# A change to a kernel

A Trainium2 kernel in raw Bass. Each change is traced through the code before it is run; then its result is given, and at the end why.

## The inputs

The reference program's inputs, by name, type and shape:

~~~text
x: float32 [6250, 32]
src: int32 [100000]
dst: int32 [100000]
edge_attr3_2x32: float32 [100000, 2, 32]
edge_attr_2: float32 [100000, 2]
edge_attr_3: float32 [100000, 3]
L0_gnn_W1a: float32 [32, 64]
L0_gnn_b1a: float32 [64]
L0_gnn_W2a: float32 [64, 64]
L0_gnn_b2a: float32 [64]
L0_gnn_W1b: float32 [64, 64]
L0_gnn_b1b: float32 [64]
L0_gnn_W2b: float32 [64, 32]
L0_gnn_b2b: float32 [32]
L1_gnn_W1: float32 [32, 32]
L1_gnn_b1: float32 [32]
L1_gnn_W2s: float32 [32, 64]
L1_gnn_b2s: float32 [64]
L1_gnn_W2d: float32 [32, 64]
L1_gnn_b2d: float32 [64]
L1_gnn_attn: float32 [1, 2, 32]
L2_gnn_weight: float32 [4, 4, 32, 32]
L3_gnn_stn1_w: float32 [125, 1, 64]
L3_gnn_stn1_b: float32 [64]
L3_gnn_stn2_w: float32 [125, 64, 64]
L3_gnn_stn2_b: float32 [64]
L3_gnn_stn3_w: float32 [64, 64]
L3_gnn_stn3_b: float32 [64]
L3_gnn_stn4_w: float32 [64, 3]
L3_gnn_stn4_b: float32 [3]
L3_gnn_conv_w: float32 [125, 32, 32]
L3_gnn_conv_b: float32 [32]
~~~

## The kernel

This version passes the check below. Parts that the changes do not touch are left out, as marked.

~~~python
from contextlib import ExitStack, contextmanager
import concourse.bass as bass
import concourse.mybir as mybir
import numpy as np
F32 = mybir.dt.float32
BF16 = mybir.dt.bfloat16
I32 = mybir.dt.int32
ALU = mybir.AluOpType
ACT = mybir.ActivationFunctionType
AX = mybir.AxisListType
N, E, P = 6250, 100000, 125
NJ, NE = N // P, E // P
LO = 128
HI = -(-N // LO)
# ... lines 15 to 21 stand in the diff
    def sem(self, name):
        s = self.nc.alloc_semaphore(name=f"{name}_{self.nc.next_id()}")
        self.made.append(s)
        return s
@contextmanager
def phase(nc):
    ph = Phase(nc)
    with ExitStack() as ctx:
        ph.ctx = ctx
        yield ph
    nc.clear_and_free_semaphores(ph.made)
    nc.all_engine_barrier()
class Chain:
    def __init__(self, eng, sem):
        self.eng, self.sem, self.base, self.n = eng, sem, 0, 0
    def after(self, ins):
        ins.then_inc(self.sem, 1)
        self.n += 1
        self.eng.wait_ge(self.sem, self.base + self.n)
    def enter(self, i, steps):
        self.start, self.steps = self.base + self.n, steps
        self.base, self.n = self.start + i * steps, 0
    def leave(self, count):
        assert self.n == self.steps, (self.n, self.steps)
        self.base, self.n = self.start + count * self.steps, 0
def sb(k, ph, name, shape, dt=F32):
    ctx = ph.ctx if ph is not None else k.ctx
    return ctx.enter_context(k.nc.sbuf_tensor(f"{name}_{k.nc.next_id()}", shape, dt))
def pb(k, ph, name, shape, dt=F32):
    return ph.ctx.enter_context(k.nc.psum_tensor(f"{name}_{k.nc.next_id()}", shape, dt))
def dram(k, name, shape, dt=F32):
    return k.nc.dram_tensor(f"{name}_{k.nc.next_id()}", shape, dt).ap()
SPLIT = 112
def dma2(eng, out, in_, sem):
    eng.dma_start(out[0:SPLIT], in_[0:SPLIT]).then_inc(sem, 16)
    eng.dma_start(out[SPLIT:P], in_[SPLIT:P]).then_inc(sem, 16)
def edges(ap):
    return ap[0:E].rearrange("(p t) f -> p t f", t=NE)
def nodes(ap):
    return ap[0:N].rearrange("(p j) f -> p j f", j=NJ)
# ... lines 62 to 65 left out
def window(ap, offset, dims):
    return bass.AP(ap.tensor, ap.offset + offset, [list(ap.ap[0]), *[list(d) for d in dims]])
def last(ap, n):
    return ap.unsqueeze(len(ap.shape)).broadcast_to([*ap.shape, n])
def constants_phase(k, weights):
# ... lines 71 to 74 left out
    k.before = sb(k, None, "before", [128, 128])
# ... lines 76 to 78 left out
    with phase(nc) as ph:
# ... lines 80 to 82 left out
        made, own, loaded = ph.sem("made"), ph.sem("own"), ph.sem("loaded")
        with nc.Block() as block:
            @block.gpsimd
            def _(pool):
                nc.gpsimd.iota(col_i[:], pattern=[[1, 128]], base=0, channel_multiplier=0)
                nc.gpsimd.iota(diff_i[:], pattern=[[1, 128]], base=0, channel_multiplier=-1).then_inc(made, 1)
            @block.sync
            def _(sp):
                for n, a in weights.items():
                    to = k.w[n][:]
                    if len(a.shape) == 3:
                        to = to.rearrange("p (a b) -> p a b", a=a.shape[1])
                    sp.dma_start(to, a).then_inc(loaded, 16)
                sp.wait_ge(loaded, 16 * len(weights))
            @block.vector
            def _(dve):
                c = Chain(dve, own)
                dve.wait_ge(made, 1)
# ... lines 101 to 107 left out
GT = 8
# ... lines 109 to 113 left out
def sort_edges(k, key_dram, width, fill):
    nc = k.nc
    rows = dram(k, "sorted_rows", [E, width])
# ... lines 117 to 121 left out
        base = sb(k, scope, "base", [LO, HI])
# ... lines 123 to 133 left out
def load_keys_phase(k, key_dram, fill, hi, lo, row):
    nc = k.nc
    with phase(nc) as ph:
        key_i, half = sb(k, ph, "key_i", [P, NE], I32), sb(k, ph, "half", [P, 2, NE], I32)
        parts = [sb(k, ph, "part", [P, NE, f], dt) for _, f, dt, _ in fill]
        loaded, numbered, own = ph.sem("loaded"), ph.sem("numbered"), ph.sem("own")
        loads = 1 + sum(src is not None for src, *_ in fill)
        with nc.Block() as block:
            @block.sync
            def _(sp):
                sp.dma_start(key_i[:], key_dram.rearrange("(p t) -> p t", t=NE)).then_inc(loaded, 16)
                for part, (src, f, _, _) in zip(parts, fill):
                    if src is not None:
                        sp.dma_start(part[:], src.rearrange("(p t) f -> p t f", t=NE)).then_inc(loaded, 16)
# ... lines 148 to 172 left out
def count_phase(k, hi, lo, is_lo, is_hi, count_s):
    nc = k.nc
    with phase(nc) as ph:
        zero16 = sb(k, ph, "zero16", [P, LO], BF16)
        count_p = pb(k, ph, "count_p", [LO, HI])
        zeroed, hot, counted = ph.sem("zeroed"), ph.sem("hot"), ph.sem("counted")
# ... lines 179 to 200 left out
def prefix_phase(k, count_s, base, first_of, count_of):
    nc = k.nc
    with phase(nc) as ph:
        below_p, total_p = pb(k, ph, "below_p", [LO, HI]), pb(k, ph, "total_p", [LO, HI])
        turned_p = pb(k, ph, "turned_p", [HI, 2, LO])
        total_s, upto = sb(k, ph, "total_s", [LO, HI]), sb(k, ph, "upto", [LO, HI])
        turned = sb(k, ph, "turned", [HI, 2, LO])
        summed, own, turns, copied, stored = (ph.sem(n) for n in ("summed", "own", "turns", "copied", "stored"))
        with nc.Block() as block:
            @block.tensor
            def _(pe):
# ... lines 212 to 215 left out
                nc.tensor.transpose(turned_p[:, 1, :], count_s[:], k.ident[:]).then_inc(turns, 1)
            @block.vector
            def _(dve):
# ... lines 219 to 225 left out
                dve.wait_ge(turns, 1)
                dve.tensor_copy(turned[:], turned_p[:]).then_inc(copied, 1)
            @block.sync
            def _(sp):
                sp.wait_ge(copied, 1)
                sp.dma_start(first_of, turned[:, 0, :]).then_inc(stored, 16)
                sp.dma_start(count_of, turned[:, 1, :]).then_inc(stored, 16)
                sp.wait_ge(stored, 32)
def place_phase(k, hi, lo, is_lo, is_hi, base, row, rows, width):
    nc = k.nc
    half = GT // 2
    pairs = NE // GT // 2
    with phase(nc) as ph:
# ... lines 239 to 250 left out
        hot, turned, copied, matched, masked, begun, moved, snapped, ranked, own, placed, seen = (ph.sem(n) for n in names)
        scattered = [ph.sem("scattered0"), ph.sem("scattered1")]
        with nc.Block() as block:
            @block.vector
            def _(dve):
# ... lines 256 to 258 left out
                with dve.Fori(0, pairs) as i:
                    c.enter(i, 4)
                    for b in range(2):
# ... lines 262 to 273 left out
                        dve.tensor_copy(row_now[b][:], row[:, bass.ds(g * GT, GT), :]).then_inc(placed, 1)
                    c.leave(pairs)
            @block.scalar
            def _(act):
                with act.Fori(0, pairs) as i:
                    for b in range(2):
                        g = i * 2 + b
                        act.wait_ge(turned, g + 1)
                        act.wait_ge(ranked, g)
                        nc.scalar.copy(lo_t16[:], turned_p[:, :, 0:P]).then_inc(copied, 1)
                        nc.scalar.copy(lo_t[:], turned_p[:, :, 0:P]).then_inc(copied, 1)
                        act.wait_ge(moved, g + 1)
                        nc.scalar.copy(next_s[b][:], next_p[:]).then_inc(snapped, 1)
            @block.tensor
            def _(pe):
                pe.wait_ge(begun, 1)
                with pe.Fori(0, pairs) as i:
                    for b in range(2):
                        g = i * 2 + b
                        pe.wait_ge(hot, g + 1)
                        pe.wait_ge(copied, g * 2)
                        for t in range(GT):
                            m = nc.tensor.transpose(turned_p[:, t, 0:P], is_lo[:, b, t, :], k.ident16[0:P, 0:P])
                        m.then_inc(turned, 1)
# ... lines 298 to 303 left out
                        m.then_inc(moved, 1)
                        pe.wait_ge(copied, g * 2 + 1)
                        pe.wait_ge(masked, g * 2)
                        for h in range(2):
                            for t in range(half):
                                one = lo_t16[:, h * half + t, :]
                                m = nc.tensor.matmul(match_p[h][:, t, :], one, one, start=True, stop=True)
                            m.then_inc(matched, 1)
                        pe.wait_ge(copied, g * 2 + 2)
# ... lines 313 to 320 left out
            def _(pool):
                with pool.Fori(0, pairs) as i:
                    for b in range(2):
                        pool.wait_ge(placed, i * 2 + b + 1)
                        pool.sem_inc(seen, 1)
# ... lines 326 to 333 left out
def make_order(k, rows, first_of, count_of, width, take):
# ... lines 335 to 339 left out
    o.first = sb(k, None, "first", [P, NJ], I32)
    o.degree = sb(k, None, "degree", [P, NJ])
    o.head = sb(k, None, "head", [P, 1], I32)
    o.kept = [sb(k, None, "kept", [P, NE, f], dt) for _, f, dt in take]
    carry_d = dram(k, "carry", [P, 1])
    with phase(nc) as ph:
# ... lines 346 to 348 left out
        first, t1, t2, some = (sb(k, ph, n, [P, NJ]) for n in ("first", "t1", "t2", "some"))
        q_i = sb(k, ph, "q_i", [P, NJ], I32)
        loaded, own, ready, stored, spread = (ph.sem(n) for n in ("loaded", "own", "ready", "stored", "spread"))
        with nc.Block() as block:
            @block.sync
            def _(sp):
                dma2(sp, row[:], edges(rows), loaded)
                sp.dma_start(first[:], first_of.rearrange("h l -> (h l)")[0:N].rearrange("(p j) -> p j", j=NJ)).then_inc(loaded, 16)
                sp.dma_start(o.degree[:], count_of.rearrange("h l -> (h l)")[0:N].rearrange("(p j) -> p j", j=NJ)).then_inc(loaded, 16)
                sp.wait_ge(ready, 1)
                sp.dma_start(key[1:P, 0:1], edges(rows)[0:P - 1, NE - 1, 0:1],
                             allow_slow_non_contiguous=True).then_inc(loaded, 16)
                sp.wait_ge(ready, 2)
                sp.dma_start(carry_d, pass_on[:]).then_inc(stored, 16)
                sp.wait_ge(stored, 16)
# ... lines 364 to 366 left out
            def _(dve):
                c = Chain(dve, own)
                dve.memset(key[:, 0:1], -1.0).then_inc(ready, 1)
# ... lines 370 to 374 left out
                dve.tensor_tensor(pass_on[:], pass_on[:], o.same[:, 0:1], ALU.mult).then_inc(ready, 1)
# ... lines 376 to 397 left out
def edge_pass(k, o, T, tables, streams, F, work, steps, out=None, keep=None, extra=(), exp_of=None):
    nc = k.nc
    pairs = NE // T // 2
    state = sb(k, None, "state", [P, max(F, 1)]) if F else None
    with phase(nc) as ph:
        got = [[sb(k, ph, "got", [P, T, w]) for _ in range(2)] for _, _, w in tables]
        read = [[sb(k, ph, "read", [P, T, w]) for _ in range(2)] for _, w in streams]
        res = [sb(k, ph, "res", [P, T, F]) for _ in range(2)] if F else None
        idx = [[sb(k, ph, "idx", [P, T], I32) for _ in range(2)] for _ in tables]
        tmp = [sb(k, ph, "tmp", [P, T, *shape]) for shape in extra]
        indexed, seen, own, done, exped = (ph.sem(n) for n in ("indexed", "seen", "own", "done", "exped"))
        gathered, loaded, stored, used = ([ph.sem(f"{n}{b}") for b in range(2)] for n in ("gathered", "loaded", "stored", "used"))
        to_exp = ph.sem("to_exp")
        stores = 32 * (bool(out is not None) + bool(keep))
        with nc.Block() as block:
            if tables:
                @block.gpsimd
                def _(pool):
                    with pool.Fori(0, pairs) as i:
                        for b in range(2):
                            g = i * 2 + b
                            pool.wait_ge(used[b], i)
                            if keep:
                                pool.wait_ge(stored[b], i * stores)
                            for n, (_, index, _) in enumerate(tables):
                                pool.tensor_copy(idx[n][b][:], index(bass.ds(g * T, T))).then_inc(indexed, 1)
                            pool.wait_ge(indexed, (g + 1) * len(tables))
                            pool.sem_inc(seen, 1)
# ... lines 426 to 440 left out
            def _(dve):
# ... lines 442 to 444 left out
                with dve.Fori(0, pairs) as i:
                    c.enter(i, 2 * (steps + (2 if F else 0)))
                    for b in range(2):
                        if tables:
                            dve.wait_ge(gathered[b], (i + 1) * (16 * T * len(tables)))
                        if streams:
                            dve.wait_ge(loaded[b], (i + 1) * (32 * len(streams)))
                        if out is not None:
                            dve.wait_ge(stored[b], i * stores)
                        at = bass.ds((i * 2 + b) * T, T)
                        src = work(dve, c, at, [x[b] for x in got], [x[b] for x in read], tmp,
                                   res[b] if F else None, (to_exp, exped, i * 2 + b + 1))
                        if F:
# ... lines 458 to 461 left out
                            dve.tensor_copy(state[:], res[b][:, T - 1, :]).then_inc(own, 1)
# ... lines 463 to 468 left out
            def _(act):
                if exp_of is None and not stores:
                    return
                with act.Fori(0, pairs) as i:
                    for b in range(2):
                        g = i * 2 + b
                        if exp_of is not None:
                            act.wait_ge(to_exp, g + 1)
                            nc.scalar.activation(tmp[exp_of][:], tmp[exp_of][:], ACT.Exp).then_inc(exped, 1)
                        if keep:
                            act.wait_ge(gathered[b], (i + 1) * (16 * T * len(tables)))
# ... lines 480 to 483 left out
                if stores:
                    for b in range(2):
                        act.wait_ge(stored[b], pairs * stores)
    return state
def carry_phase(k, o, state, F, rows, op=ALU.add, zero=0.0):
    nc = k.nc
    table = dram(k, "carried", [P + 1, F])
    with phase(nc) as ph:
# ... lines 492 to 496 left out
        own, turned, back, ready, stored = (ph.sem(n) for n in ("own", "turned", "back", "ready", "stored"))
        with nc.Block() as block:
            @block.tensor
            def _(pe):
                nc.tensor.transpose(state_p[:], state[:], k.ident[0:P, 0:P]).then_inc(turned, 1)
# ... lines 502 to 504 left out
            def _(dve):
# ... lines 506 to 511 left out
                dve.wait_ge(turned, 1)
# ... lines 513 to 516 left out
                dve.tensor_copy(total[:], back_p[:]).then_inc(ready, 1)
            @block.sync
            def _(sp):
                sp.wait_ge(own, 1)
                sp.dma_start(table[0:1, :], nothing[:]).then_inc(stored, 16)
                sp.dma_start(rows[E:E + 1, :], nothing[:]).then_inc(stored, 16)
                sp.wait_ge(ready, 1)
                sp.dma_start(table[1:P + 1, :], total[:]).then_inc(stored, 16)
                sp.wait_ge(stored, 48)
    return table
def collect_phase(k, o, rows, table, F, dest, op=ALU.add):
    nc = k.nc
    with phase(nc) as ph:
        carried = sb(k, ph, "carried", [P, NJ, F])
        gathered, own = ph.sem("gathered"), ph.sem("own")
        with nc.Block() as block:
            @block.gpsimd
            def _(pool):
                for dst, src, index in ((dest, rows, o.end), (carried, table, o.crossed)):
                    for j in range(NJ):
                        pool.indirect_dma_start(
                            out=dst[:, j, :], out_offset=None, in_=src,
                            in_offset=bass.IndirectOffsetOnAxis(ap=index[:, j:j + 1], axis=0)).then_inc(gathered, 16)
            @block.vector
            def _(dve):
                dve.wait_ge(gathered, 32 * NJ)
                dve.tensor_tensor(dest[:], dest[:], carried[:], op).then_inc(own, 1)
def scatter_nodes_phase(k, o, src, F):
    nc = k.nc
    spread, table = dram(k, "spread", [E, F]), dram(k, "node_rows", [N, F])
    head = sb(k, None, "head_row", [P, F])
    cols = 3200 // F if F in (32, 64) else 800
    with phase(nc) as ph:
        zeros = sb(k, ph, "zeros", [P, cols, F])
        zeroed = ph.sem("zeroed")
        cleared, stored, scattered = ph.sem("cleared"), ph.sem("stored"), ph.sem("scattered")
        pieces = NE // cols
        with nc.Block() as block:
# ... lines 555 to 563 left out
            def _(act):
                act.dma_start(nodes(table), src[:]).then_inc(stored, 16)
                act.wait_ge(stored, 16)
            @block.gpsimd
            def _(pool):
                pool.wait_ge(cleared, 32 * pieces)
                for j in range(NJ):
                    pool.indirect_dma_start(
                        out=spread, out_offset=bass.IndirectOffsetOnAxis(ap=o.first[:, j:j + 1], axis=0),
                        in_=src[:, j, :], in_offset=None, bounds_check=E - 1, oob_is_err=False).then_inc(scattered, 16)
                pool.wait_ge(stored, 16)
                pool.indirect_dma_start(out=head[:], out_offset=None, in_=table,
                                        in_offset=bass.IndirectOffsetOnAxis(ap=o.head[:], axis=0)).then_inc(scattered, 16)
                pool.wait_ge(scattered, 16 * (NJ + 1))
    return spread, head, table
def store_nodes_phase(k, src, F):
    nc = k.nc
    table = dram(k, "node_rows", [N, F])
    with phase(nc) as ph:
        stored = ph.sem("stored")
        with nc.Block() as block:
            @block.sync
            def _(sp):
                sp.dma_start(nodes(table), src[:]).then_inc(stored, 16)
                sp.wait_ge(stored, 16)
    return table
JG = 5
def dense_phase(k, src, K, weight, C, dest, bias=None, relu=False):
    nc = k.nc
    pairs = NJ // JG // 2
    with phase(nc) as ph:
        now = [sb(k, ph, "now", [P, JG, K]) for _ in range(2)]
        turned = [sb(k, ph, "turned", [K, JG, P]) for _ in range(2)]
        turned_p = [pb(k, ph, f"turned_p{b}", [K, JG, 128]) for b in range(2)]
        made_p = [pb(k, ph, f"made_p{b}", [P, JG, C]) for b in range(2)]
        taken, seen, flipped, copied, made, out = (ph.sem(n) for n in ("taken", "seen", "flipped", "copied", "made", "out"))
        with nc.Block() as block:
            @block.vector
            def _(dve):
                with dve.Fori(0, pairs) as i:
                    for b in range(2):
                        g = i * 2 + b
                        dve.wait_ge(copied, i * 2)
                        dve.tensor_copy(now[b][:], src[:, bass.ds(g * JG, JG), :]).then_inc(taken, 1)
                        dve.wait_ge(made, g + 1)
                        o = dest[:, bass.ds(g * JG, JG), :]
                        if relu:
                            dve.tensor_scalar(o, made_p[b][:], 0.0, None, ALU.max).then_inc(out, 1)
                        else:
                            dve.tensor_copy(o, made_p[b][:]).then_inc(out, 1)
            @block.tensor
            def _(pe):
                with pe.Fori(0, pairs) as i:
                    for b in range(2):
                        g = i * 2 + b
                        pe.wait_ge(taken, g + 1)
                        pe.sem_inc(seen, 1)
                        for j in range(JG):
                            m = nc.tensor.transpose(turned_p[b][:, j, 0:P], now[b][:, j, :], k.ident[0:P, 0:P])
                        m.then_inc(flipped, 1)
                        pe.wait_ge(copied, g + 1)
# ... lines 625 to 629 left out
                        m.then_inc(made, 1)
            @block.scalar
            def _(act):
                with act.Fori(0, pairs) as i:
                    for b in range(2):
                        act.wait_ge(flipped, i * 2 + b + 1)
                        nc.scalar.copy(turned[b][:], turned_p[b][:, :, 0:P]).then_inc(copied, 1)
def norm_phase(k, x, dest):
    nc = k.nc
    with phase(nc) as ph:
        mean, var, root = (sb(k, ph, n, [P, NJ]) for n in ("mean", "var", "root"))
        cent, sq = sb(k, ph, "cent", [P, NJ, D_IN]), sb(k, ph, "sq", [P, NJ, D_IN])
        own, ready, rooted = ph.sem("own"), ph.sem("ready"), ph.sem("rooted")
        with nc.Block() as block:
            @block.vector
            def _(dve):
# ... lines 646 to 651 left out
                dve.tensor_scalar(var[:], var[:], 1.0 / D_IN, 1e-5, ALU.mult, ALU.add).then_inc(ready, 1)
# ... lines 653 to 657 left out
            def _(act):
                act.wait_ge(ready, 1)
                nc.scalar.activation(root[:], var[:], ACT.Sqrt).then_inc(rooted, 1)
def load_phase(k, dest, src):
    with phase(k.nc) as ph:
        loaded = ph.sem("loaded")
        with k.nc.Block() as block:
            @block.sync
            def _(sp):
                sp.dma_start(dest, src).then_inc(loaded, 16)
                sp.wait_ge(loaded, 16)
def dve_phase(k, body):
    nc = k.nc
    with phase(nc) as ph:
        own = ph.sem("own")
        with nc.Block() as block:
            @block.vector
            def _(dve):
                body(dve, Chain(dve, own), ph)
def elu_phase(k, v, C, bias=None, degree=None):
    nc = k.nc
    with phase(nc) as ph:
        low, d = sb(k, ph, "low", [P, NJ, C]), sb(k, ph, "d", [P, NJ])
        own, ready, exped = ph.sem("own"), ph.sem("ready"), ph.sem("exped")
        with nc.Block() as block:
            @block.vector
            def _(dve):
                c = Chain(dve, own)
                mean_and_bias(dve, c, v, C, bias, degree, d)
                dve.tensor_scalar(low[:], v[:], 0.0, None, ALU.min).then_inc(ready, 1)
                dve.wait_ge(exped, 1)
                c.after(dve.tensor_scalar(v[:], v[:], 0.0, -1.0, ALU.max, ALU.add))
                dve.tensor_tensor(v[:], v[:], low[:], ALU.add)
            @block.scalar
            def _(act):
                act.wait_ge(ready, 1)
                nc.scalar.activation(low[:], low[:], ACT.Exp).then_inc(exped, 1)
def mean_and_bias(dve, c, v, C, bias, degree, d):
    if degree is not None:
        c.after(dve.tensor_scalar(d[:], degree[:], 1.0, None, ALU.max))
        c.after(dve.reciprocal(d[:], d[:]))
# ... lines 699 to 749 stand in the diff
                        evacuate(dve, 0, i, b, dve.tensor_copy)
            @block.scalar
            def _(act):
                if mine[1]:
                    with act.Fori(0, NJ // 2) as i:
                        for b in range(2):
                            evacuate(act, 1, i, b, nc.scalar.copy)
            @block.tensor
            def _(pe):
                with pe.Fori(0, NJ // 2) as i:
                    for b in range(2):
                        g = i * 2 + b
                        pe.wait_ge(taken, g + 1)
# ... lines 763 to 793 stand in the diff
    rows = dram(k, "rows", [E + 1, F])
    state = sb(k, None, "state", [P, F])
    dest = sb(k, None, "segment", [P, NJ, F])
    with phase(nc) as ph:
        run, flags = sb(k, ph, "run", [P, NE, F]), sb(k, ph, "flags", [P, NE])
        own, done, stored = ph.sem("own"), ph.sem("done"), ph.sem("stored")
        with nc.Block() as block:
            @block.vector
            def _(dve):
                c = Chain(dve, own)
                if op == ALU.max:
                    c.after(dve.tensor_scalar(flags[:], o.same[:], BIG, -BIG, ALU.mult, ALU.add))
# ... lines 806 to 811 left out
                dve.tensor_copy(state[:], run[:, NE - 1, :]).then_inc(done, 1)
            @block.sync
            def _(sp):
                sp.wait_ge(done, 1)
                dma2(sp, edges(rows), run[:], stored)
                sp.wait_ge(stored, 32)
    table = carry_phase(k, o, state, F, rows, op, zero)
    collect_phase(k, o, rows, table, F, dest, op)
    return dest
def expand_phase(k, o, src, F, dest):
    nc = k.nc
    spread, head, _ = scatter_nodes_phase(k, o, src, F)
    with phase(nc) as ph:
        loaded, own = ph.sem("loaded"), ph.sem("own")
        first = sb(k, ph, "first", [P, NE, F])
        with nc.Block() as block:
            @block.sync
            def _(sp):
                dma2(sp, first[:], edges(spread), loaded)
# ... lines 831 to 837 left out
def layer(k):
    outer = k.ctx
    with ExitStack() as ctx:
        k.ctx = ctx
        yield
    k.ctx = outer
def add_phase(k, dest, other):
    def body(dve, c, ph):
        dve.tensor_tensor(dest[:], dest[:], other[:], ALU.add)
    dve_phase(k, body)
def aggregate(k, o, table, index, F, dest):
    rows = dram(k, "rows", [E + 1, F])
    def work(dve, c, at, got, read, tmp, res, exp):
        return got[0]
    state = edge_pass(k, o, 50, [(table, index, F)], [], F, work, 0, out=rows)
# ... lines 853 to 870 left out
def attention_layer(k, o, x, w, r_feat):
    with layer(k):
# ... lines 873 to 877 left out
        with layer(k):
# ... lines 879 to 883 left out
            T = 50
# ... lines 885 to 899 left out
        with phase(nc) as ph:
            own, exped = ph.sem("own"), ph.sem("exped")
# ... lines 902 to 914 left out
        dve_phase(k, divide)
        def messages(dve, c, at, got, read, tmp, res, exp):
            m, red, both = tmp
# ... lines 918 to 920 left out
            c.after(dve.tensor_tensor(m[:], read[0][:], got[0][:], ALU.mult))
            c.after(dve.tensor_tensor(m[:].rearrange("p t (h f) -> p t h f", h=HEADS),
                                      m[:].rearrange("p t (h f) -> p t h f", h=HEADS),
                                      last(alpha[:, at, :], D_IN), ALU.mult))
            c.after(dve.tensor_reduce(heads, v, AX.X, ALU.max))
            dve.tensor_tensor(v, v, last(heads, D_IN), ALU.subtract).then_inc(to_exp, 1)
            dve.wait_ge(exped, n)
            c.after(dve.tensor_reduce(heads, v, AX.X, ALU.add))
            c.after(dve.reciprocal(red[:], red[:]))
            c.after(dve.tensor_tensor(v, v, last(heads, D_IN), ALU.mult))
            c.after(dve.tensor_tensor(both[:], m[:, :, 0:D_IN], m[:, :, D_IN:], ALU.add))
            return both
        rows = dram(k, "rows", [E + 1, D_IN])
        state = edge_pass(k, o, 50, [(r_feat, column_of(o.kept[1]), D_HID)], [(en_rows, D_HID)], D_IN, messages, 7,
                          out=rows, extra=[[D_HID], [HEADS], [D_IN]], exp_of=0)
        collect_phase(k, o, rows, carry_phase(k, o, state, D_IN, rows), D_IN, y)
        add_phase(k, h, y)
        dense_phase(k, h, D_IN, w["W1"][:], D_IN, y, w["b1"][:])
        add_phase(k, x, y)
def floor_clipped(dve, c, pos, clipped, q_i, top):
    c.after(dve.tensor_scalar(clipped, pos, 0.0, float(top), ALU.max, ALU.min))
    c.after(dve.tensor_copy(q_i[0], clipped))
    c.after(dve.tensor_copy(q_i[1], q_i[0]))
    c.after(dve.tensor_tensor(q_i[2], q_i[1], clipped, ALU.is_gt))
    c.after(dve.tensor_tensor(clipped, q_i[1], q_i[2], ALU.subtract))
def tent_layer(k, o, x, w):
# ... lines 947 to 954 stand in the diff
            pos, cell, q, g = (sb(k, ph, n, [P, NE, 2]) for n in ("pos", "cell", "q", "g"))
            q_i = sb(k, ph, "q_i", [P, NE, 2], I32)
            tents = [sb(k, ph, "tent", [P, NE, 2]) for _ in range(2)]
            flat = sb(k, ph, "flat", [P, NE])
            c.after(dve.tensor_scalar(pos[:], uv[:], 1.0, 1.5, ALU.add, ALU.mult))
            floor_clipped(dve, c, pos[:], cell[:], (q_i[:], q[:], g[:]), 2.5)
            for n in range(2):
                c.after(dve.tensor_scalar(q[:], cell[:], 2.0 / 3.0, -1.0 + n * 2.0 / 3.0, ALU.mult, ALU.add))
                c.after(dve.tensor_tensor(q[:], uv[:], q[:], ALU.subtract))
                c.after(dve.scalar_tensor_tensor(g[:], q[:], -1.0, q[:], ALU.mult, ALU.max))
                c.after(dve.tensor_scalar(g[:], g[:], -1.5, 1.0, ALU.mult, ALU.add))
                c.after(dve.tensor_scalar(tents[n][:], g[:], 0.0, None, ALU.max))
            for a in range(2):
# ... lines 968 to 975 stand in the diff
        def work(dve, c, at, got, read, tmp, res, exp):
            v = got[0][:].rearrange("p t (c f) -> p t c f", c=4)
            c.after(dve.tensor_tensor(v, v, last(weights[:, at, :], D_IN), ALU.mult))
            c.after(dve.tensor_reduce(tmp[0][:], got[0][:].rearrange("p t (c f) -> p t f c", c=4), AX.X, ALU.add))
            return tmp[0]
        state = edge_pass(k, o, 50, [(table, lambda at: index[:, at], 4 * D_IN)], [], D_IN, work, 2, out=rows, extra=[[D_IN]])
        collect_phase(k, o, rows, carry_phase(k, o, state, D_IN, rows), D_IN, y)
        add_phase(k, x, y)
def spline_basis(k, pseudo, whole, frac, rest):
    def body(dve, c, ph):
        q, g = sb(k, ph, "q", [P, NE, 3]), sb(k, ph, "g", [P, NE, 3])
        q_i = sb(k, ph, "q_i", [P, NE, 3], I32)
        c.after(dve.tensor_scalar(frac[:], pseudo[:], 4.0, None, ALU.mult))
        floor_clipped(dve, c, frac[:], whole[:], (q_i[:], q[:], g[:]), 3)
# ... lines 990 to 1044 stand in the diff
            def work(dve, c, at, got, read, tmp, res, exp):
                u, u1, pair, full = tmp
                five = k.column[0:P, 0:5].unsqueeze(1).unsqueeze(1).broadcast_to([P, T, 3, 5])
                under = k.column_less[0:P, 0:5].unsqueeze(1).unsqueeze(1).broadcast_to([P, T, 3, 5])
                dve.tensor_tensor(u[:], five, last(whole[:, at, :], 5), ALU.is_equal)
                c.after(dve.tensor_tensor(u1[:], under, last(whole[:, at, :], 5), ALU.is_equal))
                dve.tensor_tensor(u[:], u[:], last(rest[:, at, :], 5), ALU.mult)
                c.after(dve.tensor_tensor(u1[:], u1[:], last(frac[:, at, :], 5), ALU.mult))
                c.after(dve.tensor_tensor(u[:], u[:], u1[:], ALU.add))
                c.after(dve.tensor_tensor(pair[:], last(u[:, :, 0, :], 5),
                                          u[:, :, 1, :].unsqueeze(2).broadcast_to([P, T, 5, 5]), ALU.mult))
                c.after(dve.tensor_tensor(full[:], last(pair[:].rearrange("p t a b -> p t (a b)"), 5),
                                          u[:, :, 2, :].unsqueeze(2).broadcast_to([P, T, 25, 5]), ALU.mult))
                return full[:].rearrange("p t a b -> p t (a b)")
            state = edge_pass(k, o, T, [], [], K3, work, 5, out=rows, extra=[[3, 5], [3, 5], [5, 5], [25, 5]])
# ... lines 1060 to 1073 stand in the diff
            here, there = sb(k, None, "here", [P, NE, 3]), sb(k, None, "there", [P, NE, 3])
            dense_phase(k, v, D_HID, w["stn3_w"][:], D_HID, u, w["stn3_b"][:])
            elu_phase(k, u, D_HID)
            dense_phase(k, u, D_HID, w["stn4_w"][:], 3, t, w["stn4_b"][:])
            expand_phase(k, o, t, 3, here)
            table = store_nodes_phase(k, t, 3)
            def take(dve, c, at, got, read, tmp, res, exp):
                c.after(dve.tensor_copy(there[:, at, :], got[0][:]))
            edge_pass(k, o, 50, [(table, column_of(o.kept[0]), 3)], [], 0, take, 1)
            def shift(dve, c, ph):
                c.after(dve.tensor_tensor(pseudo[:], pseudo[:], there[:], ALU.add))
# ... lines 1085 to 1092 stand in the diff
        dve_phase(k, finish)
def program(nc, x, src, dst, edge_attr3_2x32, edge_attr_2, edge_attr_3, W1a, b1a, W2a, b2a, W1b, b1b, W2b, b2b,
            W1, b1, W2s, b2s, W2d, b2d, attn, tent_w, stn1_w, stn1_b, stn2_w, stn2_b, stn3_w, stn3_b,
            stn4_w, stn4_b, conv_w, conv_b, out, layers=4):
    k = Scope(None)
    k.nc = nc
    with ExitStack() as ctx:
        k.ctx = ctx
        as_row = lambda v: v.unsqueeze(0)
        weights = {
            "W1a": W1a, "b1a": as_row(b1a), "W2a": W2a, "b2a": as_row(b2a), "W1b": W1b, "b1b": as_row(b1b),
            "W2b": W2b, "b2b": as_row(b2b), "W1": W1, "b1": as_row(b1), "W2s": W2s, "b2s": as_row(b2s),
            "W2d": W2d, "b2d": as_row(b2d), "attn": across(attn.rearrange("a h f -> (a h f)"), P),
            "tent_w": tent_w.rearrange("a b i o -> i (a b) o"), "stn1_w": stn1_w.rearrange("k a o -> k (a o)"),
# ... lines 1107 to 1110 left out
        constants_phase(k, weights)
        k.stn2_w, k.conv_w = stn2_w.rearrange("k i o -> i k o"), conv_w.rearrange("k i o -> i k o")
        xs = sb(k, None, "xs", [P, NJ, D_IN])
        with phase(nc) as ph:
            loaded = ph.sem("loaded")
            with nc.Block() as block:
                @block.sync
                def _(sp):
                    dma2(sp, xs[:], nodes(x), loaded)
                    sp.wait_ge(loaded, 32)
        one = lambda v: v.rearrange("(e a) -> e a", a=1)
        by_dst = sort_edges(k, dst, 4, [(one(dst), 1, I32, 0), (one(src), 1, I32, 1), (None, 1, I32, 2)])
        with layer(k):
            o = make_order(k, *by_dst, 4, [(1, 1, I32), (2, 1, I32)])
# ... lines 1125 to 1135 left out
        with phase(nc) as ph:
            stored = ph.sem("stored")
            with nc.Block() as block:
                @block.sync
                def _(sp):
                    dma2(sp, nodes(out), xs[:], stored)
                    sp.wait_ge(stored, 32)
# ... lines 1143 to 1162 left out
~~~

## The check

Each version is built for the chip and then run in the instruction-level simulator with its race detector on. The run must end, and the outputs must be finite and agree with the reference within bounds. A version can fail by a data race, a semaphore race, a deadlock, NaN or inf, wrong values, a read of memory that it has not written, or a refusal by the build. The simulator fills memory that was never written with NaN and refuses most reads of bytes that still belong to an earlier tile.

## Change 1, to the kernel above

~~~diff
--- before.py
+++ after.py
@@ -15,7 +15,7 @@
 BIG = 1.0e30
 FAR = 4 * E
 D_IN, D_HID, HEADS = 32, 64, 2
-K3, CELLS = 125, 16
+K3 = 125
 class Phase:
     def __init__(self, nc):
         self.nc, self.made = nc, []
@@ -699,51 +699,50 @@
         c.after(dve.tensor_tensor(v[:], v[:], last(d[:], C), ALU.mult))
     if bias is not None:
         c.after(dve.tensor_tensor(v[:], v[:], mid(bias, NJ), ALU.add))
-def table_phase(k, src, K, weight, C, planes, side, R, table):
+def table_phase(k, src, K, weight, C, rows, side, paired, table):
     nc = k.nc
     cells = side - 1
-    width, span = R * side * C, cells * 2 * C
-    parts, per_plane = planes * side // R, side // R
-    banks = 5
-    rows = nodes(table.rearrange("(n c) f -> n (c f)", c=planes * cells * cells))
+    floats = cells * rows * 2 * C if paired else rows * side * C
+    if paired:
+        most = 512 // (side * C)
+        sizes = [min(most, rows - r) * side * C for r in range(0, rows, most)]
+    else:
+        sizes = [500] * (floats // 500)
+    starts = [sum(sizes[:q]) for q in range(len(sizes))]
+    parts, banks = len(sizes), 6
+    flat = nodes(table.rearrange("(n c) f -> n (c f)", n=N))
     with phase(nc) as ph:
         now = [sb(k, ph, "now", [P, K]) for _ in range(2)]
         turned = [sb(k, ph, "turned", [K, P]) for _ in range(2)]
-        turns = 2 if planes == 1 else 1
-        z = [sb(k, ph, "z", [P, side * span]) for _ in range(turns * planes)]
+        z = [sb(k, ph, "z", [P, floats]) for _ in range(2)]
         turned_p = pb(k, ph, "turned_p", [K, 128])
-        made_p = [pb(k, ph, f"made_p{n}", [P, width]) for n in range(banks)]
-        taken, seen, flipped, copied, made = (ph.sem(n) for n in ("taken", "seen", "flipped", "copied", "made"))
-        stored = [ph.sem("stored") for _ in z]
-        ready = ph.sem("ready")
+        made_p = [pb(k, ph, f"made_p{n}", [P, 512]) for n in range(banks)]
+        taken, seen, ready, flipped, copied, made = (
+            ph.sem(n) for n in ("taken", "seen", "ready", "flipped", "copied", "made"))
+        stored = [ph.sem("stored0"), ph.sem("stored1")]
         out = [ph.sem("out0"), ph.sem("out1")]
         mine = [[q for q in range(parts) if q % 2 == e] for e in range(2)]
         per = [len(m) for m in mine]
-        stores = 2 * 32
-        def moved(upto):
-            return [sum(q < upto for q in m) for m in mine]
+        stores = 32
         with nc.Block() as block:
             def evacuate(eng, e, i, b, copy):
                 g = i * 2 + b
-                for n, q in enumerate(mine[e]):
-                    slot = (b % turns) * planes + q // per_plane
-                    if n == 0 or q // per_plane != mine[e][n - 1] // per_plane:
-                        eng.wait_ge(stored[slot], (i if turns == 2 else g) * stores)
+                eng.wait_ge(stored[b], i * stores)
+                for q in mine[e]:
                     eng.wait_ge(made, g * parts + q + 1)
-                    r = q % per_plane * R
-                    to = z[slot][:, r * span:(r + R) * span]
-                    if R == 1:
-                        to, of = to.rearrange("p (c f) -> p c f", c=cells), window(made_p[q % banks][:], 0, [(C, cells), (1, 2 * C)])
+                    if paired:
+                        r, n = starts[q] // (side * C), sizes[q] // (side * C)
+                        to = window(z[b][:], r * 2 * C, [(rows * 2 * C, cells), (2 * C, n), (1, 2 * C)])
+                        of = window(made_p[q % banks][:], 0, [(C, cells), (side * C, n), (1, 2 * C)])
                     else:
-                        to = to.rearrange("p (r c f) -> p r c f", r=R, c=cells)
-                        of = window(made_p[q % banks][:], 0, [(side * C, R), (C, cells), (1, 2 * C)])
+                        to, of = z[b][:, starts[q]:starts[q] + sizes[q]], made_p[q % banks][:, 0:sizes[q]]
                     copy(to, of).then_inc(out[e], 1)
             @block.vector
             def _(dve):
                 with dve.Fori(0, NJ // 2) as i:
                     for b in range(2):
                         g = i * 2 + b
-                        dve.wait_ge(made, g * parts)
+                        dve.wait_ge(flipped, g)
                         dve.tensor_copy(now[b][:], src[:, bass.ds(g, 1), :].rearrange("p a k -> p (a k)")).then_inc(taken, 1)
                         dve.wait_ge(flipped, g + 1)
                         dve.tensor_copy(turned[b][:], turned_p[:, 0:P]).then_inc(copied, 1)
@@ -763,31 +762,27 @@
                         pe.sem_inc(seen, 1)
                         nc.tensor.transpose(turned_p[:, 0:P], now[b][:], k.ident[0:P, 0:P]).then_inc(flipped, 1)
                         pe.wait_ge(copied, g + 1)
-                        for e in range(2):
-                            pe.wait_ge(out[e], g * per[e])
                         for q in range(parts):
+                            if q < 2 and mine[q]:
+                                pe.wait_ge(out[q], g * per[q])
                             if q >= banks:
                                 e = (q - banks) % 2
-                                pe.wait_ge(out[e], g * per[e] + moved(q - banks + 1)[e])
-                            nc.tensor.matmul(made_p[q % banks][:], turned[b][:], weight[:, q * width:(q + 1) * width],
+                                pe.wait_ge(out[e], g * per[e] + mine[e].index(q - banks) + 1)
+                            nc.tensor.matmul(made_p[q % banks][:, 0:sizes[q]], turned[b][:],
+                                             weight[:, starts[q]:starts[q] + sizes[q]],
                                              start=True, stop=True).then_inc(made, 1)
             @block.sync
             def _(sp):
                 with sp.Fori(0, NJ // 2) as i:
                     for b in range(2):
                         g = i * 2 + b
-                        for a in range(planes):
-                            for e in range(2):
-                                sp.wait_ge(out[e], g * per[e] + moved((a + 1) * per_plane)[e])
+                        for e in range(2):
+                            if mine[e]:
+                                sp.wait_ge(out[e], (g + 1) * per[e])
                                 sp.sem_inc(ready, 1)
-                            dest = rows[:, bass.ds(g, 1), a * cells * cells * 4 * C:(a + 1) * cells * cells * 4 * C]
-                            dest = dest.rearrange("p a (c b f) -> p (a c) b f", b=2, f=2 * C)
-                            for lower in range(2):
-                                slot = (b % turns) * planes + a
-                                of = z[slot][:, lower * span:(lower + cells) * span].rearrange("p (c f) -> p c f", f=2 * C)
-                                dma2(sp, dest[:, :, lower, :], of, stored[slot])
+                        dma2(sp, flat[:, bass.ds(g, 1), :].rearrange("p a f -> p (a f)"), z[b][:], stored[b])
                 for slot in stored:
-                    sp.wait_ge(slot, NJ // turns * stores)
+                    sp.wait_ge(slot, NJ // 2 * stores)
 def segment_phase(k, o, v, F, op):
     nc = k.nc
     zero = -BIG if op == ALU.max else 0.0
@@ -947,8 +942,8 @@
     with layer(k):
         h, y = sb(k, None, "h", [P, NJ, D_IN]), sb(k, None, "y", [P, NJ, D_IN])
         norm_phase(k, x, h)
-        table = dram(k, "patches", [N * 9, 4 * D_IN])
-        table_phase(k, h, D_IN, w["tent_w"], D_IN, 1, 4, 4, table)
+        table = dram(k, "patches", [N * 12, 2 * D_IN])
+        table_phase(k, h, D_IN, w["tent_w"], D_IN, 4, 4, True, table)
         weights, index = sb(k, None, "weights", [P, NE, 4]), sb(k, None, "index", [P, NE], I32)
         uv = o.kept[1]
         def basis(dve, c, ph):
@@ -968,8 +963,8 @@
                 for b in range(2):
                     dve.tensor_tensor(weights[:, :, 2 * a + b], tents[a][:, :, 0], tents[b][:, :, 1], ALU.mult)
             c.after(dve.tensor_copy(flat[:], o.kept[0][:, :, 0]))
-            c.after(dve.scalar_tensor_tensor(flat[:], flat[:], 3.0, cell[:, :, 0], ALU.mult, ALU.add))
             c.after(dve.scalar_tensor_tensor(flat[:], flat[:], 3.0, cell[:, :, 1], ALU.mult, ALU.add))
+            c.after(dve.scalar_tensor_tensor(flat[:], flat[:], 4.0, cell[:, :, 0], ALU.mult, ALU.add))
             dve.tensor_copy(index[:], flat[:])
         dve_phase(k, basis)
         rows = dram(k, "rows", [E + 1, D_IN])
@@ -990,55 +985,79 @@
         c.after(dve.tensor_tensor(frac[:], frac[:], whole[:], ALU.subtract))
         dve.tensor_scalar(rest[:], frac[:], -1.0, 1.0, ALU.mult, ALU.add)
     dve_phase(k, body)
-def corner_weights(k, o, whole, frac, rest, weights, index):
-    def body(dve, c, ph):
-        pair, flat = sb(k, ph, "pair", [P, NE, 4]), sb(k, ph, "flat", [P, NE])
-        side = (rest, frac)
-        for b in range(2):
-            for d in range(2):
-                m = dve.tensor_tensor(pair[:, :, 2 * b + d], side[b][:, :, 1], side[d][:, :, 2], ALU.mult)
-        c.after(m)
-        for a in range(2):
-            dve.tensor_tensor(weights[:, :, 4 * a:4 * a + 4], pair[:], last(side[a][:, :, 0], 4), ALU.mult)
-        c.after(dve.tensor_copy(flat[:], o.kept[0][:, :, 0]))
-        for scale, d in ((5.0, 0), (4.0, 1), (4.0, 2)):
-            c.after(dve.scalar_tensor_tensor(flat[:], flat[:], scale, whole[:, :, d], ALU.mult, ALU.add))
-        dve.tensor_copy(index[0][:], flat[:])
-        dve.tensor_scalar(index[1][:], flat[:], float(CELLS), None, ALU.add)
-    dve_phase(k, body)
-def spline_conv(k, o, h, K, weight, C, whole, frac, rest, dest, T):
-    table = dram(k, "corners", [N * 5 * CELLS, 4 * C])
+SPAN = 7
+def spline_conv(k, o, h, K, weight, C, paired, pseudo, dest, T):
+    unit, gathers = (2 * C, 1) if paired else (C, 2)
+    per_node = 4 * 25 if paired else K3
+    table = dram(k, "corners", [N * per_node, unit])
     with layer(k):
         loaded_weight = sb(k, None, "conv_weight", [K, K3 * C])
         load_phase(k, loaded_weight[:].rearrange("p (a b) -> p a b", a=K3), weight)
-        table_phase(k, h, K, loaded_weight, C, 5, 5, 1, table)
+        if paired:
+            plain, loaded_weight = loaded_weight, sb(k, None, "turned_weight", [K, K3 * C])
+            def permute(dve, c, ph):
+                dve.tensor_copy(loaded_weight[:].rearrange("p (s g q) -> p g s q", s=5, g=5),
+                                plain[:].rearrange("p (g s q) -> p g s q", s=5, g=5))
+            dve_phase(k, permute)
+        table_phase(k, h, K, loaded_weight, C, 25, 5, paired, table)
     with layer(k):
-        weights = sb(k, None, "weights", [P, NE, 8])
-        index = [sb(k, None, "index", [P, NE], I32) for _ in range(2)]
-        corner_weights(k, o, whole, frac, rest, weights, index)
+        index = [sb(k, None, "index", [P, NE], I32) for _ in range(gathers)]
+        weight_rows = dram(k, "corner_weights", [E, 8])
+        with layer(k):
+            weights = sb(k, None, "weights", [P, NE, 8])
+            whole, frac, rest = (sb(k, None, n, [P, NE, 3]) for n in ("whole", "frac", "rest"))
+            spline_basis(k, pseudo, whole, frac, rest)
+            def corners(dve, c, ph):
+                pair, flat = sb(k, ph, "pair", [P, NE, 4]), sb(k, ph, "flat", [P, NE])
+                side = (rest, frac)
+                for b in range(2):
+                    for d in range(2):
+                        m = dve.tensor_tensor(pair[:, :, 2 * b + d], side[b][:, :, 1], side[d][:, :, 2], ALU.mult)
+                c.after(m)
+                for a in range(2):
+                    dve.tensor_tensor(weights[:, :, 4 * a:4 * a + 4], pair[:], last(side[a][:, :, 0], 4), ALU.mult)
+                c.after(dve.tensor_copy(flat[:], o.kept[0][:, :, 0]))
+                for scale, d in ((4.0, 2), (5.0, 1), (5.0, 0)) if paired else ((5.0, 0), (5.0, 1), (5.0, 2)):
+                    c.after(dve.scalar_tensor_tensor(flat[:], flat[:], scale, whole[:, :, d], ALU.mult, ALU.add))
+                for a in range(gathers):
+                    dve.tensor_scalar(index[a][:], flat[:], 25.0 * a, None, ALU.add)
+            dve_phase(k, corners)
+            load_phase(k, edges(weight_rows), weights[:])
         rows = dram(k, "rows", [E + 1, C])
         def work(dve, c, at, got, read, tmp, res, exp):
             for a in range(2):
-                v = got[a][:].rearrange("p t (c f) -> p t c f", c=4)
-                m = dve.tensor_tensor(v, v, last(weights[:, at, 4 * a:4 * a + 4], C), ALU.mult)
+                for b in range(2):
+                    g = got[0 if paired else a]
+                    first = b * 5 + a if paired else b * 5
+                    v = window(g[:], first * unit, [(SPAN * unit, T), (C, 2), (1, C)])
+                    of = last(read[0][:, :, 4 * a + 2 * b:4 * a + 2 * b + 2], C)
+                    m = dve.tensor_tensor(v, v, of, ALU.mult)
+            c.after(m)
+            def corner(a, b, d):
+                first = b * 5 + a if paired else b * 5
+                return window(got[0 if paired else a][:], first * unit + d * C, [(SPAN * unit, T), (1, C)])
+            for a in range(2):
+                for b in range(2):
+                    m = dve.tensor_tensor(corner(a, b, 0), corner(a, b, 0), corner(a, b, 1), ALU.add)
             c.after(m)
             for a in range(2):
-                m = dve.tensor_reduce(tmp[a][:], got[a][:].rearrange("p t (c f) -> p t f c", c=4), AX.X, ALU.add)
+                m = dve.tensor_tensor(corner(a, 0, 0), corner(a, 0, 0), corner(a, 1, 0), ALU.add)
             c.after(m)
-            c.after(dve.tensor_tensor(tmp[0][:], tmp[0][:], tmp[1][:], ALU.add))
-            return tmp[0]
-        tables = [(table, lambda at: index[0][:, at], 4 * C), (table, lambda at: index[1][:, at], 4 * C)]
-        state = edge_pass(k, o, T, tables, [], C, work, 3, out=rows, extra=[[C], [C]])
+            c.after(dve.tensor_tensor(corner(0, 0, 0), corner(0, 0, 0), corner(1, 0, 0), ALU.add))
+            first = got[0][:]
+            return first[:, :, 0:C]
+        tables = [(table, lambda at, a=a: index[a][:, at], SPAN * unit) for a in range(gathers)]
+        state = edge_pass(k, o, T, tables, [(weight_rows, 8)], C, work, 4, out=rows)
         collect_phase(k, o, rows, carry_phase(k, o, state, C, rows), C, dest)
 def spline_layer(k, o, x, w):
     with layer(k):
         h, y = sb(k, None, "h", [P, NJ, D_IN]), sb(k, None, "y", [P, NJ, D_IN])
         v = sb(k, None, "v", [P, NJ, D_HID])
-        whole, frac, rest = (sb(k, None, n, [P, NE, 3]) for n in ("whole", "frac", "rest"))
         pseudo = o.kept[2]
         norm_phase(k, x, h)
-        spline_basis(k, pseudo, whole, frac, rest)
         with layer(k):
+            whole, frac, rest = (sb(k, None, n, [P, NE, 3]) for n in ("whole", "frac", "rest"))
+            spline_basis(k, pseudo, whole, frac, rest)
             sums = sb(k, None, "sums", [P, NJ, K3])
             rows = dram(k, "rows", [E + 1, K3])
             T = 25
@@ -1060,14 +1079,7 @@
             collect_phase(k, o, rows, carry_phase(k, o, state, K3, rows), K3, sums)
             dense_phase(k, sums, K3, w["stn1_w"][:], D_HID, v)
         elu_phase(k, v, D_HID, w["stn1_b"][0:P], o.degree)
-        with layer(k):
-            half = sb(k, None, "half", [P, 2, NJ, D_IN])
-            for n in range(2):
-                spline_conv(k, o, v, D_HID, k.stn2_w[:, :, n * D_IN:(n + 1) * D_IN], D_IN, whole, frac, rest,
-                            half[:, n], 20)
-            def join(dve, c, ph):
-                dve.tensor_copy(v[:].rearrange("p j (n f) -> p n j f", n=2), half[:])
-            dve_phase(k, join)
+        spline_conv(k, o, v, D_HID, k.stn2_w, D_HID, False, pseudo, v, 16)
         elu_phase(k, v, D_HID, w["stn2_b"][0:P], o.degree)
         with layer(k):
             u, t = sb(k, None, "u", [P, NJ, D_HID]), sb(k, None, "t", [P, NJ, 3])
@@ -1085,8 +1097,7 @@
                 c.after(dve.tensor_tensor(pseudo[:], pseudo[:], here[:], ALU.subtract))
                 dve.tensor_scalar(pseudo[:], pseudo[:], 0.0, 1.0, ALU.max, ALU.min)
             dve_phase(k, shift)
-        spline_basis(k, pseudo, whole, frac, rest)
-        spline_conv(k, o, h, D_IN, k.conv_w, D_IN, whole, frac, rest, y, 20)
+        spline_conv(k, o, h, D_IN, k.conv_w, D_IN, True, pseudo, y, 20)
         def finish(dve, c, ph):
             mean_and_bias(dve, c, y, D_IN, w["conv_b"][0:P], o.degree, sb(k, ph, "d", [P, NJ]))
             dve.tensor_tensor(x[:], x[:], y[:], ALU.add)
~~~

### Trace

**1. The diff, hunk by hunk.**
- `CELLS` goes.
- `table_phase`: `z` becomes two buffers of `floats`; six `made_p` of `[P, 512]`; `stored` and `out` waits rewritten; DVE waits on `flipped` instead of `made`; one `dma2` per node column.
- `tent_layer`: table `[N * 12, 2 * D_IN]`, index order changed.
- `spline_conv`: tables `[N*125, C]` or `[N*100, 2C]`, a `permute`, weights through DRAM `corner_weights`, gathers of `SPAN * unit`, sums in place in `got`.
- `spline_layer`: `whole/frac/rest` shortened in life; one 64-wide call at T=16 replaces two halves; the last call is paired at T=20.

**2. Sizes in table_phase.** Tent: side*C=128, `most`=4, `sizes`=[512], parts=1, floats=3*4*64=768=12*64. Unpaired: floats=25*5*64=8000, 16 pieces of 500, equal to 125*64. Paired spline: side*C=160, `most`=3, eight pieces of 480 and one of 160, sum 4000=K3*32; floats=4*25*64=6400=100*64. Every matmul is at most 512 fp32, one bank. Six full banks plus `turned_p` make seven of the eight. The tent call already allocated 512-float tensors after `turned_p`.

**3. Bank reuse.** Piece q uses bank q%6, and 6 is even, so bank parity is piece parity. At q=6, g=0, PE waits `out[0] >= 0 + mine[0].index(0)+1` = 1. At q=15 it waits `out[1] >= index(9)+1` = 5: pieces 1,3,5,7,9. In the next node, q=0 waits `out[0] >= 8` and q=1 waits `out[1] >= 8`, covering banks 0 to 5. With nine pieces, per=[5,4]; q=8 waits `out[0] >= 5g + 2`, after piece 2. With one piece, `mine[1]` is empty; ACT is guarded by `if mine[1]`, SP by `if mine[e]`, and PE runs only q=0. The one reader of each bank is accounted for; no collision appears.

**4. Does the removed `made` wait expose `turned[b]`?** DVE overwrites `turned[b]` at g, last read by the matmuls of g-2. DVE's own `evacuate` for g-1 waited `made >= (g-1)*parts + q + 1`, at least (g-1)*parts+1, which includes all of g-2. `now[b]` was read by transpose g-2; `flipped >= g` covers it. `turned_p` is rewritten only after PE waited `copied >= g` in its previous trip. All three orders survive.

**5. z and stores.** `evacuate` waits `stored[b] >= i*32`. At i=0 this is 0; at i=1 it needs both DMAs of the former store; the last trip waits 768 and the ending wait is 25*32=800. SP issues only after `out[e] >= (g+1)*per[e]` from each active engine, and each of those waited on `stored[b]` beforehand. Thus increments of consecutive passes cannot mix, which heeds the Trainium skill's DMA warning about two transfers in flight sharing one semaphore: the only sharers are the two halves, waited as 32. SP waits on the final writes of both buffers before the clear. No cycle: DVE finishes g-1 before it needs PE for g.

**6. Paired layout.** Destination `(rows*2C, cells), (2C, n), (1, 2C)` puts column c, row r at c*rows+r. Source reads c*C with span 2C, at most 3*32+64=160, inside the 160 written per row. Tent: index=(node*3+cell1)*4+cell0; two consecutive rows give (r,c),(r,c+1),(r+1,c),(r+1,c+1), which is weight order 2a+b. `permute` makes r=a1*5+a0, with 160 = five third-axis cells by 32. Index=((node*4+w2)*5+w1)*5+w0. It agrees.

**7. Can a gather run past a table?** `whole` is 0..3. Unpaired, the second index peaks at 75+15+3+25=118, and 118+6=124, the last row of the node. Paired: 75+15+3=93, 93+6=99. Tent: cell peaks at 2, so 2*4+2+1=11. The last node stays inside too. Whole rows of `z` are stored, so the unused middle units are written bytes. Flat values stay below 781,250, exact in fp32.

**8. Gather wider than a table row.** `edge_pass` would take offsets in units of `unit` and length from `got`. The gather lines (426-440) are left out, and the Trainium skill does not say how the builder treats this width mismatch. It remains a risk, not a finding.

**9. work in spline_conv.** Paired units are b*5+a = 0,1,5,6; unpaired are 0 and 5 in each of two gathers. `v` is `[P,T,2,C]`, and `read` broadcast from two weights has that shape. Products touch disjoint regions, then d, then b, then a are folded, each stage behind `c.after`. Do earlier members of a stage, which have no increment, finish before the wait passes? Vector is a strict FIFO, and the wait is on the stage's last instruction. Chain steps count 4, matching `work, 4`. The returned AP `[P,T,C]` is of the kind that the K3 pass returns, and `aggregate` already returns `got[0]`.

**10. Trips and streams.** T=16 gives 25 pairs, 25*32=800; T=20 gives 20, also 800. Gather count is at most 25*16*16*2=12800, the same as before. `weight_rows` is `[E,8]`, stored by `load_phase` with a full wait, before `edge_pass`; `messages` already combines one stream with a table. `unit` and `a=a` are bound correctly.

**11. Lives and weights.** The first basis lives through stn1. stn2 recomputes from unshifted `pseudo`, the last call from shifted `pseudo`. `dest=v` is written in `collect_phase`, long after `table_phase` read v. The old halves joined in (n f) order equal the 64-wide result.

**12. Space.** Unpaired pass: `got` 4*16*7*64*4=114,688; `res` 8,192; `read` 1,024; `idx` 256; state 256; index 6,400; h, y, v 25,600. That is 156,416 bytes before x, `o` and constants. Visible residents (x 6,400, `pseudo` 9,600, `same` and an index at 3,200 each, small tables) suggest roughly 190 KB against about 208 KiB usable; the exact total cannot be formed. `table_phase` needs 32,000+64,000 and is smaller.

**13. Weighing.** No ordering, index or shape fault was found. The riskiest new access is the seven-unit gather; the clip to 3 with `per_node` 125 or 100 closes its bounds, ending exactly on the node's last row. What remains is how the builder takes the width mismatch and the unprinted residents in SBUF. The forecast is a pass.

Verdict before the run: it passes the check (chance of passing: 77 in 100).

### Result

The version passed the check.

## Why change 1 passed

A near version was refused by the build:

~~~text
AssertionError: ran out of SBUF while allocating tensor got_11747 (dt.float32[125, 16, 448]); need 28672B, have 736B (base=228608, top=229344)
  line 1073, in spline_layer: spline_conv(k, o, v, D_HID, k.stn2_w, D_HID, False, whole, frac, rest, v, 16)
  line 1041, in spline_conv: state = edge_pass(k, o, T, tables, [], C, work, 4, out=rows, extra=[[4, C]])
  line 403, in edge_pass: got = [[sb(k, ph, "got", [P, T, w]) for _ in range(2)] for _, _, w in tables]
  line 49, in sb: return ctx.enter_context(k.nc.sbuf_tensor(f"{name}_{k.nc.next_id()}", shape, dt))
~~~

From that version to this one (the hunks that bear on the fault; 2 others are left out):

~~~diff
--- before.py
+++ after.py
@@ -987,5 +987,5 @@
     dve_phase(k, body)
 SPAN = 7
-def spline_conv(k, o, h, K, weight, C, paired, whole, frac, rest, dest, T):
+def spline_conv(k, o, h, K, weight, C, paired, pseudo, dest, T):
     unit, gathers = (2 * C, 1) if paired else (C, 2)
     per_node = 4 * 25 if paired else K3
@@ -993,32 +993,37 @@
     with layer(k):
         loaded_weight = sb(k, None, "conv_weight", [K, K3 * C])
+        load_phase(k, loaded_weight[:].rearrange("p (a b) -> p a b", a=K3), weight)
         if paired:
-            for first in range(5):
-                load_phase(k, loaded_weight[:].rearrange("p (s g t) -> p s g t", s=5, g=5)[:, :, first, :],
-                           weight[:, first * 25:(first + 1) * 25, :].rearrange("i (s t) f -> i s (t f)", s=5))
-        else:
-            load_phase(k, loaded_weight[:].rearrange("p (a b) -> p a b", a=K3), weight)
+            plain, loaded_weight = loaded_weight, sb(k, None, "turned_weight", [K, K3 * C])
+            def permute(dve, c, ph):
+                dve.tensor_copy(loaded_weight[:].rearrange("p (s g q) -> p g s q", s=5, g=5),
+                                plain[:].rearrange("p (g s q) -> p g s q", s=5, g=5))
+            dve_phase(k, permute)
         table_phase(k, h, K, loaded_weight, C, 25, 5, paired, table)
     with layer(k):
-        weights = sb(k, None, "weights", [P, NE, 8])
         index = [sb(k, None, "index", [P, NE], I32) for _ in range(gathers)]
-        def corners(dve, c, ph):
-            pair, flat = sb(k, ph, "pair", [P, NE, 4]), sb(k, ph, "flat", [P, NE])
-            side = (rest, frac)
-            for b in range(2):
-                for d in range(2):
-                    m = dve.tensor_tensor(pair[:, :, 2 * b + d], side[b][:, :, 1], side[d][:, :, 2], ALU.mult)
-            c.after(m)
-            for a in range(2):
-                dve.tensor_tensor(weights[:, :, 4 * a:4 * a + 4], pair[:], last(side[a][:, :, 0], 4), ALU.mult)
-            c.after(dve.tensor_copy(flat[:], o.kept[0][:, :, 0]))
-            for scale, d in ((4.0, 2), (5.0, 1), (5.0, 0)) if paired else ((5.0, 0), (5.0, 1), (5.0, 2)):
-                c.after(dve.scalar_tensor_tensor(flat[:], flat[:], scale, whole[:, :, d], ALU.mult, ALU.add))
-            for a in range(gathers):
-                dve.tensor_scalar(index[a][:], flat[:], 25.0 * a, None, ALU.add)
-        dve_phase(k, corners)
+        weight_rows = dram(k, "corner_weights", [E, 8])
+        with layer(k):
+            weights = sb(k, None, "weights", [P, NE, 8])
+            whole, frac, rest = (sb(k, None, n, [P, NE, 3]) for n in ("whole", "frac", "rest"))
+            spline_basis(k, pseudo, whole, frac, rest)
+            def corners(dve, c, ph):
+                pair, flat = sb(k, ph, "pair", [P, NE, 4]), sb(k, ph, "flat", [P, NE])
+                side = (rest, frac)
+                for b in range(2):
+                    for d in range(2):
+                        m = dve.tensor_tensor(pair[:, :, 2 * b + d], side[b][:, :, 1], side[d][:, :, 2], ALU.mult)
+                c.after(m)
+                for a in range(2):
+                    dve.tensor_tensor(weights[:, :, 4 * a:4 * a + 4], pair[:], last(side[a][:, :, 0], 4), ALU.mult)
+                c.after(dve.tensor_copy(flat[:], o.kept[0][:, :, 0]))
+                for scale, d in ((4.0, 2), (5.0, 1), (5.0, 0)) if paired else ((5.0, 0), (5.0, 1), (5.0, 2)):
+                    c.after(dve.scalar_tensor_tensor(flat[:], flat[:], scale, whole[:, :, d], ALU.mult, ALU.add))
+                for a in range(gathers):
+                    dve.tensor_scalar(index[a][:], flat[:], 25.0 * a, None, ALU.add)
+            dve_phase(k, corners)
+            load_phase(k, edges(weight_rows), weights[:])
         rows = dram(k, "rows", [E + 1, C])
         def work(dve, c, at, got, read, tmp, res, exp):
-            both = tmp[0]
             for a in range(2):
                 for b in range(2):
@@ -1026,18 +1031,22 @@
                     first = b * 5 + a if paired else b * 5
                     v = window(g[:], first * unit, [(SPAN * unit, T), (C, 2), (1, C)])
-                    of = last(weights[:, at, 4 * a + 2 * b:4 * a + 2 * b + 2], C)
+                    of = last(read[0][:, :, 4 * a + 2 * b:4 * a + 2 * b + 2], C)
                     m = dve.tensor_tensor(v, v, of, ALU.mult)
             c.after(m)
-            for n, (a, b) in enumerate(((0, 0), (0, 1), (1, 0), (1, 1))):
-                g = got[0 if paired else a]
+            def corner(a, b, d):
                 first = b * 5 + a if paired else b * 5
-                one, two = (window(g[:], first * unit + d * C, [(SPAN * unit, T), (1, C)]) for d in range(2))
-                m = dve.tensor_tensor(both[:, :, n, :], one, two, ALU.add)
+                return window(got[0 if paired else a][:], first * unit + d * C, [(SPAN * unit, T), (1, C)])
+            for a in range(2):
+                for b in range(2):
+                    m = dve.tensor_tensor(corner(a, b, 0), corner(a, b, 0), corner(a, b, 1), ALU.add)
             c.after(m)
-            c.after(dve.tensor_tensor(both[:, :, 0:2, :], both[:, :, 0:2, :], both[:, :, 2:4, :], ALU.add))
-            c.after(dve.tensor_tensor(both[:, :, 0, :], both[:, :, 0, :], both[:, :, 1, :], ALU.add))
-            return both[:, :, 0, :]
+            for a in range(2):
+                m = dve.tensor_tensor(corner(a, 0, 0), corner(a, 0, 0), corner(a, 1, 0), ALU.add)
+            c.after(m)
+            c.after(dve.tensor_tensor(corner(0, 0, 0), corner(0, 0, 0), corner(1, 0, 0), ALU.add))
+            first = got[0][:]
+            return first[:, :, 0:C]
         tables = [(table, lambda at, a=a: index[a][:, at], SPAN * unit) for a in range(gathers)]
-        state = edge_pass(k, o, T, tables, [], C, work, 4, out=rows, extra=[[4, C]])
+        state = edge_pass(k, o, T, tables, [(weight_rows, 8)], C, work, 4, out=rows)
         collect_phase(k, o, rows, carry_phase(k, o, state, C, rows), C, dest)
 def spline_layer(k, o, x, w):
@@ -1045,9 +1054,9 @@
         h, y = sb(k, None, "h", [P, NJ, D_IN]), sb(k, None, "y", [P, NJ, D_IN])
         v = sb(k, None, "v", [P, NJ, D_HID])
-        whole, frac, rest = (sb(k, None, n, [P, NE, 3]) for n in ("whole", "frac", "rest"))
         pseudo = o.kept[2]
         norm_phase(k, x, h)
-        spline_basis(k, pseudo, whole, frac, rest)
         with layer(k):
+            whole, frac, rest = (sb(k, None, n, [P, NE, 3]) for n in ("whole", "frac", "rest"))
+            spline_basis(k, pseudo, whole, frac, rest)
             sums = sb(k, None, "sums", [P, NJ, K3])
             rows = dram(k, "rows", [E + 1, K3])
@@ -1071,5 +1080,5 @@
             dense_phase(k, sums, K3, w["stn1_w"][:], D_HID, v)
         elu_phase(k, v, D_HID, w["stn1_b"][0:P], o.degree)
-        spline_conv(k, o, v, D_HID, k.stn2_w, D_HID, False, whole, frac, rest, v, 16)
+        spline_conv(k, o, v, D_HID, k.stn2_w, D_HID, False, pseudo, v, 16)
         elu_phase(k, v, D_HID, w["stn2_b"][0:P], o.degree)
         with layer(k):
~~~

The tightest place is SBUF in the 64-wide `edge_pass` at T=16. The near version stopped at a `got` of 28,672 bytes with 736 left. At that point it still held `weights` (25,600) and `whole`, `frac`, `rest` (28,800), and it had yet to allocate a `tmp` of 16,384 from `extra=[[4, C]]`.

This version closes the inner `with layer(k):` after `load_phase(k, edges(weight_rows), weights[:])`. That frees 54,400 bytes before `edge_pass`, where `[(weight_rows, 8)]` costs only 1,024 for `read`. Sums are folded in place in `got`, so `tmp` is gone.

Counting back, the refused `got` must be the fourth: 228,608 − 3·28,672 = 142,592 stood before the first. Had it been the third, this version would need 241,024 and could not build. Now 88,192 stands there, plus 114,688 + 1,024 + 8,192 + 256 = 212,352, under the top of 229,344. The deciding rule, live tensors must stay below `top`, comes from the message.

The DRAM round trip is ordered by `sp.wait_ge(loaded, 16)`. The gathers stay inside a node: 118 + 6 = 124 and 93 + 6 = 99.

The trace in hindsight. The forecast was right. Steps 3 to 7 close the bank, store and bounds risks; step 12 met the tightest place but did not settle it. Step 12's "roughly 190 KB" stands: counting from the near version's message gives an end address of 212,352, which includes the 16 KiB of DMA scratch; less that, it is about 191 KiB. Its subtotal of 156,416 is right; the other residents and the reserved bytes together come to 55,936. Its "about 208 KiB usable" is the Trainium skill's SBUF figure, and the message's top of 229,344 is an address: less the 16 KiB of DMA scratch it is about 208 KiB, so the two agree. Step 8 rested on left-out gather lines and step 12 on unprinted residents. The pass settles both doubts for the build and the simulator; the wide gather on a chip is not run.

To carry over. When a change widens gather buffers, add up in bytes everything still live at that allocation, and check that each large tensor moved to DRAM leaves its scope before the buffers are made and is read back only after its store was awaited.
